# A change to a kernel

A Trainium2 kernel in raw Bass. Each change is traced through the code before it is run; then its result is given, and at the end why.

## The inputs

From the reference program:

~~~python
kernel_name = 'mk_seq_postln_d1_jaxref_r8_3904c6'
_drawn_inputs = setup_inputs
def setup_inputs(seed: int=0):
    np.random.seed(seed)
    _w = jnp.asarray
    def _L0_attn_setup():
        import jax, jax.numpy as jnp
        import numpy as np
        D_MODEL, N_HEADS, BATCH, SEQ = (128, 16, 2, 256)
        def get_freqs(seq, n_dim):
            inv_freq = 1.0 / 10000.0 ** (jnp.arange(0, n_dim, 2, dtype=jnp.float32) / n_dim)
            pos = jnp.arange(seq, dtype=jnp.float32)
            return pos[:, None] * inv_freq[None, :]
        def rope(x, freq):
            cos = jnp.cos(freq)[None, :, None, :]
            sin = jnp.sin(freq)[None, :, None, :]
            x1, x2 = (x[..., ::2], x[..., 1::2])
            r1 = x1 * cos - x2 * sin
            r2 = x1 * sin + x2 * cos
            return jnp.stack([r1, r2], axis=-1).reshape(x.shape)
        key = jax.random.key(seed)
        ks = jax.random.split(key, 5)
        w_scale = 0.01
        return {'x': jax.random.normal(ks[0], (BATCH, SEQ, D_MODEL), dtype=jnp.float32), 'qw': jax.random.normal(ks[1], (D_MODEL, D_MODEL), dtype=jnp.float32) * w_scale, 'kw': jax.random.normal(ks[2], (D_MODEL, D_MODEL), dtype=jnp.float32) * w_scale, 'vw': jax.random.normal(ks[3], (D_MODEL, D_MODEL), dtype=jnp.float32) * w_scale, 'ow': jax.random.normal(ks[4], (D_MODEL, D_MODEL), dtype=jnp.float32) * w_scale}
    _L0_attn_in = _L0_attn_setup()
    def _L0_ffn_setup():
        import jax, jax.numpy as jnp
        import numpy as np
        B, S, D, F, E, K = (4, 256, 128, 512, 4, 2)
        key = jax.random.key(seed)
        k = jax.random.split(key, 6)
        x = jax.random.normal(k[0], (B, S, D), jnp.float32)
        router_w = jax.random.normal(k[1], (D, E), jnp.float32) * D ** (-0.5)
        router_b = jnp.zeros((E,), jnp.float32)
        w1 = jax.random.normal(k[2], (E, D, F), jnp.float32) * 0.02
        w3 = jax.random.normal(k[3], (E, D, F), jnp.float32) * 0.02
        w2 = jax.random.normal(k[4], (E, F, D), jnp.float32) * 0.02
        return {'x': x, 'router_w': router_w, 'router_b': router_b, 'w1': w1, 'w3': w3, 'w2': w2}
    _L0_ffn_in = _L0_ffn_setup()
    _d = {'L0_attn_x': _L0_attn_in['x'], 'L0_attn_qw': _L0_attn_in['qw'], 'L0_attn_kw': _L0_attn_in['kw'], 'L0_attn_vw': _L0_attn_in['vw'], 'L0_attn_ow': _L0_attn_in['ow'], 'L0_ffn_router_w': _L0_ffn_in['router_w'], 'L0_ffn_router_b': _L0_ffn_in['router_b'], 'L0_ffn_w1': _L0_ffn_in['w1'], 'L0_ffn_w3': _L0_ffn_in['w3'], 'L0_ffn_w2': _L0_ffn_in['w2']}
    _x0 = _d['L0_attn_x']
    _d['L0_attn_x'] = jax.random.normal(jax.random.fold_in(jax.random.key(seed), 1), (2, 1024, 128), dtype=_x0.dtype)
    del _x0
    return _d
def setup_inputs(seed=0):
    import zlib
    import numpy as np
    out = dict(_drawn_inputs(seed))
    spreads = {'L0_ffn_router_b': (0.0, 0.8)}
    factors = {'L0_attn_qw': 8.0,
     'L0_attn_kw': 8.0,
     'L0_attn_vw': 8.0,
     'L0_attn_ow': 8.0,
     'L0_ffn_router_w': 8.0,
     'L0_ffn_w1': 6.408,
     'L0_ffn_w3': 6.392,
     'L0_ffn_w2': 6.372}
    for name, (base, spread) in spreads.items():
        noise = np.random.default_rng([zlib.crc32(name.encode()), seed]).standard_normal(out[name].shape)
        drawn = base * np.exp(spread * noise) if base else spread * noise
        out[name] = jnp.asarray(drawn.astype(out[name].dtype))
    for name, factor in factors.items():
        out[name] = (out[name] * factor).astype(out[name].dtype)
    return out
~~~

## The kernel

This version passes the check below. Parts that the changes do not touch are left out, as marked.

~~~python
from contextlib import ExitStack
import numpy as np
import concourse.bass as bass
from concourse import mybir
F32 = mybir.dt.float32
F32R = mybir.dt.float32r
BF16 = mybir.dt.bfloat16
ALU = mybir.AluOpType
ACT = mybir.ActivationFunctionType
AX = mybir.AxisListType
P = 128
B, S, D = 2, 1024, 128
H = 16
DH = D // H
E, F = 4, 512
T = B * S
EPS = 1e-5
GH = 4
QD = P // GH
NG = H // GH
GROUPS = B * NG
CH = 512
NC = S // CH
CHUNKS = T // CH
TI = CH // P
NB = CH // QD
KT = S // P
# ... lines 28 to 32 left out
UNITS = E * FT
S_UNITS = [(0, j, 0) for j in range(CH // QD)]
S_UNITS += [(1, j, half) for j in range(CH // QD, S // QD) for half in range(2)]
# ... lines 36 to 42 stand in the diff
NS = len(S_UNITS)
NT = len(T_UNITS)
SEG_S = [sum(u[0] == c for u in S_UNITS) for c in range(NC)]
# ... lines 46 to 62 stand in the diff
    t_units += [(u, 1) for u in T_UNITS[:T_END[0]]] if with_s else []
    def s_work(units):
        return sum(60 + min(CH, QD * (j + 1) - half * CH) for _, j, half in units)
    def t_work(units):
        return sum(60 + t_heads(c, kt) * (CH - t_off(c, kt)) for (c, kt, _), _ in units)
    plan = []
    done_s = 0
    if not with_t:
        for unit in s_units:
            if done_s in PROJ_AT:
                plan.append(("P", PROJ_FIRST + PROJ_AT.index(done_s)))
# ... lines 74 to 80 left out
    def pv(t):
        c, kt = T_TILES[t]
        return [("PV", c, kt)] + ([("OCOPY", c)] if kt == TI * (c + 1) - 1 else [])
    for x, ((c, kt, h), ahead) in enumerate(t_units):
        at = T_UNITS.index((c, kt, h)) + NT * ahead
        plan.append(("T", c, kt, h, ahead))
        if not with_s and at in C_AT:
# ... lines 88 to 100 left out
        if with_t and at == NORM0_AT:
            plan.append(("NORM", 0))
    assert done_s == len(s_units)
    if not with_s:
        for t in range(NPV):
            if T_END[t] + lag > NT:
                plan += pv(t)
        plan.append(("NORM", NC - 1))
    plan.append(("END",))
    uses = iter(range(len(plan)))
    return [(*step, next(uses)) if step[0] in ("MROWS", "NORM") else step for step in plan]
# ... lines 112 to 121 stand in the diff
STAT_STEP = Y_STEP + UNITS - FT + 1
VAR_STEP = RSTD_STEP = STAT_STEP + 1
Z_STEP = VAR_STEP + 1
HEAD = Z_STEP + 1 - UNITS
assert C_STEPS <= UNITS and Y_STEP + UNITS > Z_STEP
def transformer_block(nc, x_tok, x_feat, qw, kw, vw, ow, router_w, router_b, w_all,
                      cos_t, sin_t, ident_d, mask_d, tri_d, out):
    nc.disable_value_cache = True
    ctx = ExitStack()
    with ctx:
        def sb(name, shape, dt=F32):
# ... lines 133 to 140 stand in the diff
        ident = sb("ident", [P, P])
        tri = sb("tri", [P, 2, E * E])
        wqk = sb("wqk", [P, 4, D])
        wv, wo = sb("wv", [P, D]), sb("wo", [P, D])
        rw, rb = sb("rw", [P, E]), sb("rb", [P, E])
        xT = sb("xT", [P, T])
        x_res = sb("x_res", [P, T // P, D])
# ... lines 148 to 152 left out
        q_op = [sb(f"q_op{u}", [P, S // QD, GH, QD], F32R) for u in range(2)]
        k_op = [sb(f"k_op{u}", [P, S], F32R) for u in range(2)]
        v_op = [sb(f"v_op{u}", [P, KT, GH, QD]) for u in range(2)]
        num = sb("num", [P, PB, GH, CH])
        maxima = sb("maxima", [P, 2, S // QD])
        neg_max = [sb(f"neg_max{c}", [P, 2 * CH // QD]) for c in range(NC)]
        max_rows = [sb(f"max_rows{c}", [2 * CH // QD, P]) for c in range(NC)]
        o_sb = [sb(f"o_sb{c}", [P, CH]) for c in range(NC)]
# ... lines 161 to 165 left out
        causal, masked_s = resid, (mg_w, mg_t, x1_w)
# ... lines 167 to 179 left out
        y_sb, z_sb = (num[:, 2, i, :].rearrange("p (i d) -> p i d", i=TI) for i in range(2))
        ld_proj, ld_v, ld_res, ld_small = (sem(n) for n in ("ld_proj", "ld_v", "ld_res", "ld_small"))
        ld_tab = [sem(f"ld_tab{c}") for c in range(NC)]
        ld_x = [sem(f"ld_x{ch}") for ch in range(CHUNKS)]
        ld_w = sem("ld_w")
        zeros_stored = sem("zeros_stored")
        ops_filled = sem("ops_filled")
        q_loaded = [[sem(f"q_loaded{u}{c}") for c in range(NC)] for u in range(2)]
        k_loaded = [[sem(f"k_loaded{u}{c}") for c in range(NC)] for u in range(2)]
        v_laid = [sem(f"v_laid{u}") for u in range(2)]
        rot_ready, proj_ready, turned, roped_ready, hi_ready, lo_ready = (sem(n) for n in (
# ... lines 191 to 200 stand in the diff
        c_mg, c_mgt, c_mgs, c_y, c_var, c_rstd, c_x1, c_x1t, c_hi, c_log, c_lo, c_tanh, c_store, c_top = (
            sem(n) for n in ("c_mg", "c_mgt", "c_mgs", "c_y", "c_var", "c_rstd", "c_x1", "c_x1t",
                             "c_hi", "c_log", "c_lo", "c_tanh", "c_store", "c_top"))
        c_done, c_x1s = sem("c_done"), sem("c_x1s")
        f_ab, f_silu, f_hid, f_hi, f_lo, f_eo, f_tr, f_y = (sem(n) for n in (
            "f_ab", "f_silu", "f_hid", "f_hi", "f_lo", "f_eo", "f_tr", "f_y"))
        f_w2 = sem("f_w2")
        c_step, f_step = sem("c_step"), sem("f_step")
        f_var, f_rstd, f_z = sem("f_var"), sem("f_rstd"), sem("f_z")
        out_stored = sem("out_stored")
        block = ctx.enter_context(nc.Block())
        @block.sync
        def _(sp):
            sp.sem_inc(out_stored, 16)
            for w, i in ((qw, 0), (kw, 2)):
                sp.dma_start(wqk[:, i, :], w).then_inc(ld_proj, 16)
            for ch in range(CHUNKS):
                sp.dma_start(xT[:, ch * CH:(ch + 1) * CH], x_feat[:, ch * CH:(ch + 1) * CH]).then_inc(ld_x[ch], 16)
                if ch < NC:
                    cols = slice(ch * CH, (ch + 1) * CH)
                    sp.dma_start(cos_sb[:, cols], cos_t[:, cols]).then_inc(ld_tab[ch], 16)
                    sp.dma_start(sin_sb[:, cols], sin_t[:, cols]).then_inc(ld_tab[ch], 16)
                if ch == 0:
                    sp.dma_start(wv[:, :], vw).then_inc(ld_v, 16)
            sp.wait_ge(causal_cleared, 1)
            for dst, src in ((ident[:, :], ident_d), (causal[:, CH - QD:CH], mask_d)):
                sp.dma_start(dst, src).then_inc(ld_small, 16)
            sp.wait_ge(ops_filled, 1)
# ... lines 229 to 231 left out
            sp.wait_ge(ops_filled, 2)
# ... lines 233 to 244 left out
            def store(n):
                ch, is_k = divmod(n, 2)
                b, c = divmod(ch, NC)
                cols = slice(c * CH, (c + 1) * CH)
                heads = slice(b * H, (b + 1) * H)
                dram = k_dram if is_k else q_dram
                hi_at, lo_at = ((0, 2), 1) if is_k else ((0, 1), 2)
                sp.wait_ge(hi_ready, n + 1)
# ... lines 253 to 256 left out
                sp.wait_ge(lo_ready, n + 1)
# ... lines 258 to 260 left out
            def stored(chunks):
                for i in range(2):
                    sp.wait_ge(hilo_stored[i], 3 * 16 * chunks)
            for n in range(2 * NC):
                store(n)
                if n == 2 * NC - 2:
                    sp.wait_ge(zeros_stored, 16 * (1 + B))
# ... lines 268 to 273 left out
            for n in range(2 * NC, 2 * CHUNKS):
                store(n)
            sp.wait_ge(ops_filled, 3)
            for c in range(NC):
                load_q(1, 1, c)
                load_k(1, 1, c)
            stored(CHUNKS)
            for dst, src in ((wo[:, :], ow), (rw[:, :], router_w),
# ... lines 282 to 295 stand in the diff
                                max_rows[c][:, h * QD:(h + 1) * QD])\
                                .then_inc(rows_loaded[c], 16)
                    if not load:
                        continue
                    if step == ("T", 1, 0, 0, 0):
# ... lines 301 to 307 stand in the diff
                    if step == ("END",):
# ... lines 309 to 320 stand in the diff
                    .then_inc(out_stored, 16)
            sp.wait_ge(out_stored, 16 * CHUNKS + 16)
        @block.gpsimd
        def _(pool):
            for credit in (w_split,):
                pool.sem_inc(credit, 1)
            pool.memset(flat[0].bitcast(F32), 0.0).then_inc(ops_filled, 1)
            pool.memset(k_op[0][:, :].bitcast(F32), 1.0).then_inc(ops_filled, 1)
# ... lines 329 to 335 left out
            pool.memset(o_sb[NC - 1][:, :], 1.0).then_inc(ops_filled, 1)
            pool.memset(minus_half[:, :], -0.5).then_inc(ops_filled, 1)
            def lay_v(g, b, u):
                pool.tensor_copy(v_op[u][:, :, :, 0:DH],
                                 v_tok[:, bass.ds(b * KT, KT), bass.ds(g * GH * DH, GH * DH)]
                                 .rearrange("p k (h d) -> p k h d", h=GH)).then_inc(v_laid[u], 1)
            def stage(plan, n, u, split=False):
                for step in plan:
                    if plan is STEADY and step == ("T", 1, 1, 0, 0):
                        pool.wait_ge(pv_done, PB + NPV * n)
                        lay_v((n + 1) % NG, (n + 1) // NG, u)
                    if step[0] == "C":
                        between(0, step[1], first=True)
                    if step[0] != "T":
                        continue
                    _, c, kt, h, ahead = step
                    if kt >= TI * c and h + t_heads(c, kt) == GH:
                        t = T_TILES.index((c, kt))
                        off = t_off(c, kt)
                        pool.wait_ge(t_exped, TB + NT * (n + ahead) + T_END[t])
                        tile = num[:, t % PB, :, off:off + P]
# ... lines 357 to 363 stand in the diff
                            .then_inc(w_split, 1)
            pool.wait_ge(v_cleared, 4)
            pool.wait_ge(v_copied, CHUNKS)
            lay_v(0, 0, 0)
            stage(PROLOGUE, -1, 0)
            for i in range(0, GROUPS // 2 - 1):
                stage(STEADY, i * 2, 1, split=True)
                stage(STEADY, i * 2 + 1, 0, split=True)
            stage(STEADY, GROUPS - 2, 1)
            def between(ch, r, first=False):
# ... lines 374 to 399 left out
        def _(act):
            for credit in (c_hi, c_mgs, c_store, o_copied):
                act.sem_inc(credit, 1)
            act.wait_ge(ld_proj, 32)
            for i in (0, 2):
                pair = wqk[:, i, :].rearrange("p (n two) -> p n two", two=2)
                turn = wqk[:, i + 1, :].rearrange("p (n two) -> p n two", two=2)
                act.activation(turn[:, :, 0], pair[:, :, 1], ACT.Copy, scale=-1.0)
                act.activation(turn[:, :, 1], pair[:, :, 0], ACT.Copy).then_inc(rot_ready, 1)
# ... lines 409 to 415 stand in the diff
                act.wait_ge(roped_ready, n + 1)
                if n >= 2:
                    act.wait_ge(hilo_stored[n % 2], 3 * 16 * (n // 2))
                act.activation(rope_hi[:, n % 2, :].bitcast(F32R), roped[:, n % 2, :], ACT.Copy)\
# ... lines 420 to 422 left out
            act.sem_inc(t_exped, TB)
            def stage(plan, n, split=False):
                scale = float(DH) ** -0.5
                for step in plan:
                    if split and step == ("T", 0, 0, 0, 1):
                        act.wait_ge(ld_w, (n + 1) * 16)
                        act.activation(w_hi[:, bass.ds(n * PIECE, PIECE)], w_raw[:, :], ACT.Copy)\
                            .then_inc(w_hi_done, 1)
                    if step[0] == "T":
                        _, c, kt, h, ahead = step
                        k = NT * (n + ahead) + T_UNITS.index((c, kt, h))
                        t = NPV * ahead + T_TILES.index((c, kt))
                        off, heads = t_off(c, kt), t_heads(c, kt)
# ... lines 436 to 448 stand in the diff
            stage(PROLOGUE, -1)
            for i in range(0, GROUPS // 2 - 1):
                stage(STEADY, i * 2, split=True)
                stage(STEADY, i * 2 + 1, split=True)
            stage(STEADY, GROUPS - 2)
# ... lines 454 to 460 stand in the diff
                                   .rearrange("p g i r -> p i g r"), ACT.Copy).then_inc(c_mg, 1)
                if r == 1:
                    act.wait_ge(c_mgt, 1 + ch + 1)
                    act.wait_ge(c_y, 1 + ch)
                    act.activation(mg_t[:, :], turns[:, :], ACT.Copy).then_inc(c_mgs, 1)
                if r == 7:
                    act.wait_ge(c_x1t, 1 + ch + 1)
                    act.activation(x1_hi[:, bass.ds(ch * CH, CH)], turns[:, :], ACT.Copy).then_inc(c_hi, 1)
                if r == 8:
                    act.wait_ge(c_log, 1 + ch)
                    act.wait_ge(c_lo, 1 + ch + 1)
                    act.activation(x1_tw[:, :], turns[:, :], ACT.Copy).then_inc(c_x1s, 1)
# ... lines 473 to 480 left out
            def experts_hi(ch, n):
                if 1 <= n <= UNITS:
# ... lines 483 to 485 left out
                    act.activation(hid_hi[:, m % HB, :], hid[:, m % HB, :], ACT.Copy).then_inc(f_hi, 1)
            def experts_silu(ch, n):
                if n < UNITS:
                    act.wait_ge(f_ab, ch * UNITS + n + 1)
                    act.wait_ge(f_hid, ch * UNITS + n + 1)
                    act.activation(silu_sb[:, n % 2, :], bank[2 * (n % 2)][:, :], ACT.Silu).then_inc(f_silu, 1)
                if n >= EO_STEP and (n - EO_STEP) % FT == 0 and n < EO_STEP + UNITS:
# ... lines 493 to 495 left out
                    act.activation(eo_sb[:, e % 2, :], bank[4 + e % 2][:, :], ACT.Copy).then_inc(f_eo, 1)
            stage(LAST, GROUPS - 1)
            act.sem_inc(f_eo, 2)
# ... lines 499 to 514 left out
        def _(dve):
            for credit in (c_lo, c_done, c_x1, c_top, f_y, f_z):
                dve.sem_inc(credit, 1)
            steps = [0]
            def step_done(ins, looped=None):
# ... lines 520 to 526 stand in the diff
            for u in range(2):
                dve.memset(v_op[u][:, :, :, :], 0.0).then_inc(v_cleared, 1)
            dve.wait_ge(v_cleared, 2)
# ... lines 530 to 536 left out
                                  ALU.subtract).then_inc(lo_ready, 1)
            def rotate(n):
# ... lines 539 to 545 stand in the diff
                    if n >= 2:
                        dve.wait_ge(roped_ready, n - 1)
                    dve.tensor_tensor(by_cos[:, n % 2, :], bank[pair][:, :], cos_sb[:, cols], ALU.mult)
                    dve.tensor_tensor(by_sin[:, n % 2, :], bank[pair + 1][:, :], sin_sb[:, cols], ALU.mult)\
# ... lines 550 to 553 left out
                rotate(n)
            def split_max(s, c, chain):
# ... lines 556 to 562 stand in the diff
                    chain = chain + 1
                dve.tensor_scalar(neg_max[c][:, 0:m].bitcast(F32R), top_m, -1.0, None, ALU.mult).then_inc(dve_step, 1)
# ... lines 565 to 571 stand in the diff
                        _, c, j, half = step
# ... lines 573 to 588 stand in the diff
                            chain = chain + 1
                        if done == NS:
                            split_max(s, 1, chain)
                            chain = chain + 2
                    if step[0] == "P":
# ... lines 594 to 606 stand in the diff
                        dve.tensor_tensor(
# ... lines 608 to 624 stand in the diff
                    dve.bn_stats(stats[:, i, :], src(i)).then_inc(step_sem, 1)
            def variance(step_sem, chain, var_sem):
                for i in range(TI):
                    dve.wait_ge(step_sem, chain + (i + 1))
                    dve.bn_aggr(mv[:, i, :], stats[:, i, :]).then_inc(step_sem, 1)
                dve.wait_ge(step_sem, chain + 2 * TI)
                dve.tensor_scalar(veps[:, :], mv[:, :, 1], EPS, None, ALU.add).then_inc(var_sem, 1)
            def normalise(src, dst, done_sem):
                for i in range(TI):
                    ins = dve.tensor_scalar(dst(i), src(i), mv[:, i, 0:1], rstd[:, i:i + 1], ALU.subtract, ALU.mult)
                ins.then_inc(done_sem, 1)
            def between(ch, r, first=False):
                C_CHAIN = 1 + 2 * TI + 12
                turns = bank[0] if first else bank[7]
                def then(ins, k):
                    ins.then_inc(c_step, 1)
# ... lines 641 to 676 left out
                if r == 11:
# ... lines 678 to 682 left out
                    dve.scalar_tensor_tensor(logits[:, :, :], second[:, :].unsqueeze(2).broadcast_to([P, TI, E]), -0.5,
                                             logits[:, :, :], ALU.mult, ALU.add).then_inc(c_top, 1)
                if r == C_STEPS - 1:
# ... lines 686 to 689 left out
                    dve.tensor_tensor(gates[:, bass.ds(ch * TI, TI), :], gate_w[:, :, :], chosen[:, :, :],
                                      ALU.mult).then_inc(c_done, 1)
                    dve.wait_ge(c_done, 1 + 2 * ch + 2)
            def experts(ch, n):
                if n < UNITS:
                    dve.wait_ge(f_silu, ch * UNITS + n + 1)
                    dve.wait_ge(f_lo, ch * UNITS + n + 1)
                    dve.tensor_tensor(hid[:, n % HB, :], bank[2 * (n % 2) + 1][:, :], silu_sb[:, n % 2, :],
                                      ALU.mult).then_inc(f_hid, 1)
                if n >= Y_STEP and (n - Y_STEP) % FT == 0 and n < Y_STEP + UNITS:
# ... lines 700 to 705 left out
                    for i in range(TI):
                        before = y_sb[:, i, :] if e else \
                            x1[:, bass.ds(ch * TI + i, 1), :].rearrange("p i d -> p (i d)")
                        ins = dve.scalar_tensor_tensor(
                            y_sb[:, i, :], bank[6][:, i * D:(i + 1) * D],
                            gates[:, bass.ds(ch * TI + i, 1), e:e + 1].rearrange("p i e -> p (i e)"),
                            before, ALU.mult, ALU.add)
                    ins.then_inc(f_y, 1)
# ... lines 714 to 718 left out
                if n == Z_STEP:
                    dve.wait_ge(out_stored, ch * 16 + 16)
                    dve.wait_ge(f_rstd, ch + 1)
# ... lines 722 to 728 stand in the diff
                for n in range(HEAD, HEAD + UNITS):
                    if n >= UNITS:
# ... lines 731 to 736 left out
        def _(pe):
            for credit in (c_mgt, c_y, c_log, c_x1t):
                pe.sem_inc(credit, 1)
            pe.wait_ge(rot_ready, 2)
            def project(n):
                ch, is_k = divmod(n, 2)
                if n >= 2:
                    pe.wait_ge(turned, n - 1)
# ... lines 745 to 751 stand in the diff
                if ch == 0:
                    pe.wait_ge(ld_v, 16)
# ... lines 754 to 760 stand in the diff
                project(n)
                if n == PROJ_FIRST - 2:
# ... lines 763 to 769 stand in the diff
                def once(semaphore, value, key):
                    if key not in seen:
                        seen.add(key)
                        pe.wait_ge(semaphore, value)
                for step in plan:
                    if step[0] == "S":
                        _, c, j, half = step
                        k = S_UNITS.index((c, j, half))
                        once(q_loaded[u][c], turn_u * (16 * GH), ("q", c))
# ... lines 779 to 787 stand in the diff
                        else:
                            pe.wait_ge(turned, step[1])
                    if step[0] == "V":
# ... lines 791 to 796 stand in the diff
                        k = NT * (n + ahead) + T_UNITS.index((c, kt, h))
# ... lines 798 to 808 stand in the diff
                        off = t_off(c, kt)
                        once(v_laid[v], turn_v, "v")
                        if kt == 0:
                            pe.wait_ge(o_copied, 1 + NC * n + c)
                        pe.wait_ge(t_exped, TB + NT * n + T_END[t])
                        if kt >= TI * c:
                            pe.wait_ge(masked, NC * TI * n + kt + 1)
                        for h in range(GH):
                            ins = pe.matmul(o_bank[h * QD:(h + 1) * QD, off:CH], v_op[v][:, kt, h, :],
                                            num[:, t % PB, h, off:CH], start=kt == 0, stop=kt == TI * (c + 1) - 1,
                                            tile_position=(0, h * QD))
                        ins.then_inc(pv_done, 1)
                    if step[0] == "MROWS":
# ... lines 822 to 847 stand in the diff
                    pe.wait_ge(c_mg, ch + 1)
                    pe.wait_ge(c_top, 1 + ch)
                    for i in range(TI):
                        ins = pe.transpose(turns[:, i * P:(i + 1) * P], mg_w[:, i * P:(i + 1) * P], ident[:, :])
                    ins.then_inc(c_mgt, 1)
                if r == 1:
                    pe.wait_ge(c_mgs, 1 + ch + 1)
                    for i in range(TI):
                        ins = pe.matmul(turns[:, i * D:(i + 1) * D], mg_t[:, i * P:(i + 1) * P], wo[:, :],
                                        start=True, stop=True)
                    ins.then_inc(c_y, 1)
                if r == 6:
                    pe.wait_ge(c_x1, 1 + ch + 1)
                    for i in range(TI):
                        ins = pe.transpose(turns[:, i * P:(i + 1) * P], x1_w[:, i * P:(i + 1) * P], ident[:, :])
                    ins.then_inc(c_x1t, 1)
                if r == 8:
                    pe.wait_ge(c_x1s, ch + 1)
                    for i in range(TI):
                        ins = pe.matmul(turns[:, i * E:(i + 1) * E], x1_tw[:, i * P:(i + 1) * P], rw[:, :],
                                        start=True, stop=True)
                    ins.then_inc(c_log, 1)
            def experts(ch, n):
                if n < UNITS:
# ... lines 872 to 874 left out
                    for w in range(2):
                        at = slice(w * E * F + n * P, w * E * F + (n + 1) * P)
                        for k, (ws, xs) in enumerate(((w_hi, x1_hi), (w_hi, x1_lo), (w_lo, x1_hi))):
                            ins = pe.matmul(bank[2 * (n % 2) + w][:, :], ws[:, at], xs[:, bass.ds(ch * CH, CH)],
                                            start=k == 0, stop=k == 2)
                    ins.then_inc(f_ab, 1)
                if W2_LAG <= n < UNITS + W2_LAG:
# ... lines 882 to 886 left out
                    at = slice(2 * E * F + m * P, 2 * E * F + (m + 1) * P)
                    for k, (ws, hs) in enumerate(((w_hi, hid_hi), (w_hi, hid_lo), (w_lo, hid_hi))):
                        ins = pe.matmul(bank[4 + e % 2][:, :], ws[:, at], hs[:, m % HB, :],
                                        start=f == 0 and k == 0, stop=f == FT - 1 and k == 2)
                    ins.then_inc(f_w2, 1)
                if n >= TR_STEP and (n - TR_STEP) % FT == 0 and n < TR_STEP + UNITS:
                    e = (n - TR_STEP) // FT
                    pe.wait_ge(f_eo, ch * E + e + 1 + 2)
                    pe.wait_ge(f_y, 1 + ch * E + e)
                    for i in range(TI):
# ... lines 897 to 912 stand in the diff
                        experts(i + 1, n - UNITS)
                    experts(i, n)
# ... lines 915 to 917 left out
def kernel(**inputs):
# ... lines 919 to 921 left out
    tokens = x.reshape(T, D)
# ... lines 923 to 927 left out
    row = (np.arange(D) % DH) // 2
# ... lines 929 to 947 left out
~~~

## The check

Each version is built for the chip and then run in the instruction-level simulator with its race detector on. The run must end, and the outputs must be finite and agree with the reference within bounds. A version can fail by a data race, a semaphore race, a deadlock, NaN or inf, wrong values, a read of memory that it has not written, or a refusal by the build. The simulator fills memory that was never written with NaN and refuses most reads of bytes that still belong to an earlier tile. The race detector takes semaphore waits and drains, with what follows from them, as order. Queue order serves between TensorE's matmuls and transposes, except in the row-tile case below; on another engine it does not order a compute instruction's write after an earlier compute instruction's read, whatever the distance. It also counts as data races, when nothing orders them, two engines on one PSUM bank and 32-partition quadrant, reads included; two matmuls from different row tiles of one tiling mode into one bank and quadrant; and two Pool instructions in which different Q7 cores both read or both write the same 16 partitions, the cores being counted from each operand's start partition. A wait on an engine's compute instruction covers its earlier compute instructions. Most reads of SBUF or PSUM bytes last written under another tensor's name are refused, padding included.

## Change 1, to the kernel above

~~~diff
--- before.py
+++ after.py
@@ -36,7 +36,7 @@
 def t_off(c, kt):
     return P * max(0, kt - TI * c)
 def t_heads(c, kt):
-    return CH // (CH - t_off(c, kt))
+    return 2 if CH - t_off(c, kt) > CH // 2 else GH
 T_TILES = [(c, kt) for c in range(NC) for kt in range(TI * (c + 1))]
 T_UNITS = [(c, kt, h) for c, kt in T_TILES for h in range(0, GH, t_heads(c, kt))]
 T_END = [sum(u[:2] in T_TILES[:t + 1] for u in T_UNITS) for t in range(len(T_TILES))]
@@ -46,17 +46,18 @@
 SEG_T = [sum(u[0] == c for u in T_UNITS) for c in range(NC)]
 NPV = len(T_TILES)
 SB = 3
-TB = 3
+TB = 2
 HB = 4
 PB = 3
+WARM = 5
 C_STEPS = 15
-C_AT = [4 + (7 * r) // 3 for r in range(C_STEPS)]
+C_AT = [2 + 16 * r // 14 for r in range(C_STEPS)]
 PROJ_FIRST = 6
 PROJ_AT = (6, 14, 20)
 V_AT = (10, 17, 19)
-S_LATE, S_EARLY = 0, 3
-MROWS_AT, NORM_AT, MROWS0_AT, NORM0_AT = 5, 9, 18, 21
-PV_LAG, PV_LAG_LAST = 3, 6
+S_LATE, S_EARLY = 0, 2
+MROWS_AT, NORM_AT, MROWS0_AT, NORM0_AT = 2, 4, 9, 11
+PV_LAG, PV_LAG_LAST = 2, 3
 def stage_plan(with_s, with_t):
     s_units = S_UNITS if with_s else []
     t_units = [(u, 0) for u in T_UNITS[T_END[0]:]] if with_t else []
@@ -112,10 +113,18 @@
 PROLOGUE = stage_plan(True, False)
 STEADY = stage_plan(True, True)
 LAST = stage_plan(False, True)
-SMALL_0 = sum(x[0] in ("MROWS", "NORM") for x in PROLOGUE)
 SMALL = sum(x[0] in ("MROWS", "NORM") for x in STEADY)
+STAGES = [PROLOGUE] + [STEADY] * (GROUPS - 1) + [LAST]
+JOBS = [(s, step) for s, plan in enumerate(STAGES) for step in plan if step[0] in ("S", "MROWS", "NORM")]
+JOB = {x: i for i, x in enumerate(JOBS)}
+NJOBS = len(JOBS)
+LAST_JOBS = sum(s < GROUPS for s, _ in JOBS)
+def last_norm(s, c):
+    at = [JOB[x] for x in JOBS if x[1][:2] == ("NORM", c) and x[0] <= s
+          and (x[0] < s or STAGES[s].index(x[1]) < STAGES[s].index(("OCOPY", c)))]
+    return at[-1] + 1 if at else 0
 PIECE = 3 * E * F // (GROUPS - 2)
-assert NS % SB == 0 and NPV % PB == 0
+assert NPV % PB == 0
 W2_LAG = 3
 EO_STEP = FT - 1 + W2_LAG
 TR_STEP = Y_STEP = EO_STEP + 1
@@ -133,8 +142,15 @@
             return ctx.enter_context(nc.sbuf_tensor(name, shape, dt))
         def sem(name):
             return ctx.enter_context(nc.semaphore(name))
-        bank = [ctx.enter_context(nc.psum_tensor(f"bank{i}", [P, CH], F32)) for i in range(8)]
-        s_bank, t_bank, o_bank, small_bank = bank[0:3], bank[3:6], bank[6], bank[7]
+        def ps(name, *banks):
+            return ctx.enter_context(nc.psum_tensor(name, [P, *banks, CH], F32))
+        low = [ps(f"bank{i}") for i in range(2)]
+        t_bank = [ps(f"t_bank{i}", 2) for i in range(TB)]
+        o_bank, small_bank = ps("o_bank"), ps("small_bank")
+        bank = [*low, *(t[:, i, :] for t in t_bank for i in range(2)), o_bank, small_bank]
+        job_bank = [low[0], low[1], small_bank]
+        def ring(s, step):
+            return small_bank if s == GROUPS else job_bank[JOB[s, step] % SB]
         q_dram = nc.dram_tensor("q_scratch", (B * H, QROWS, S), F32).ap()
         k_dram = nc.dram_tensor("k_scratch", (B * H, QD, S), F32).ap()
         cos_sb, sin_sb = sb("cos_sb", [P, S]), sb("sin_sb", [P, S])
@@ -191,10 +207,10 @@
             "rot_ready", "proj_ready", "turned", "roped_ready", "hi_ready", "lo_ready"))
         hilo_stored = [sem(f"hilo_stored{i}") for i in range(2)]
         v_proj, v_cleared, v_copied = (sem(n) for n in ("v_proj", "v_cleared", "v_copied"))
-        s_ready, s_reduced = sem("s_ready"), sem("s_reduced")
+        job_ready, job_read = sem("job_ready"), sem("job_read")
         t_ready, t_exped = sem("t_ready"), sem("t_exped")
         masked, pv_done, o_copied = sem("masked"), sem("pv_done"), sem("o_copied")
-        max_split, small_ready, small_read = sem("max_split"), sem("small_ready"), sem("small_read")
+        max_split = sem("max_split")
         rows_loaded = [sem(f"rows_loaded{c}") for c in range(NC)]
         dve_step = sem("dve_step")
         w_split, w_hi_done, causal_cleared = sem("w_split"), sem("w_hi_done"), sem("causal_cleared")
@@ -282,14 +298,14 @@
                              (tri[:, :, :], tri_d), (rb[:, :], router_b.partition_broadcast(P))):
                 sp.dma_start(dst, src).then_inc(ld_small, 16)
             sp.dma_start(x_res[:, :, :], x_tok.rearrange("(t p) d -> p t d", p=P)).then_inc(ld_res, 16)
-            def stage(plan, s, u, small, load=False):
+            def stage(plan, s, u, load=False):
                 n = s - 1
                 v = 1 - u
                 for step in plan:
                     if step[0] == "MROWS":
                         _, c, use = step
                         to = u if (c == 0 or plan is PROLOGUE) else v
-                        sp.wait_ge(small_read, small + use + 1)
+                        sp.wait_ge(job_read, SB + JOB[s, step] + 1)
                         for h in range(GH):
                             sp.dma_start(
                                 q_op[to][h * QD + KROWS:h * QD + QROWS, c * NB:(c + 1) * NB, h, :].bitcast(F32),
@@ -301,7 +317,7 @@
                         sp.wait_ge(t_ready, NT * n + SEG_T[0])
                         load_q(s + 1, v, 0)
                     if step == ("T", 1, TI, 0, 0):
-                        sp.wait_ge(t_ready, NT * n + SEG_T[0] + TI * GH)
+                        sp.wait_ge(t_ready, NT * n + T_END[2 * TI - 1])
                         load_k(s + 1, v, 0)
                         sp.wait_ge(w_split, 1 + n)
                         sp.dma_start(w_raw[:, :], w_all[:, bass.ds(n * PIECE, PIECE)]).then_inc(ld_w, 16)
@@ -309,12 +325,8 @@
                         sp.wait_ge(t_ready, NT * n + NT)
                         load_q(s + 1, v, 1)
                         load_k(s + 1, v, 1)
-            stage(PROLOGUE, 0, 0, 0)
-            for i in range(0, GROUPS // 2 - 1):
-                stage(STEADY, i * 2 + 1, 1, i * (2 * SMALL) + SMALL_0, load=True)
-                stage(STEADY, i * 2 + 2, 0, i * (2 * SMALL) + SMALL_0 + SMALL, load=True)
-            stage(STEADY, GROUPS - 1, 1, SMALL_0 + (GROUPS - 2) * SMALL)
-            stage(LAST, GROUPS, 0, SMALL_0 + (GROUPS - 1) * SMALL)
+            for s, plan in enumerate(STAGES):
+                stage(plan, s, s % 2, load=0 < s < GROUPS - 1)
             for ch in range(0, CHUNKS):
                 sp.wait_ge(f_z, 1 + ch + 1)
                 sp.dma_start(out[bass.ds(ch * CH, CH), :].rearrange("(t p) d -> p t d", p=P), z_sb[:, :, :])\
@@ -357,7 +369,7 @@
                         pool.affine_select(out=tile, in_=tile, compare_op=ALU.is_ge, fill=0.0, base=0,
                                            pattern=[[0, GH], [1, P]], channel_multiplier=-1)\
                             .then_inc(masked, 1)
-                    if split and step == ("T", 0, 0, GH - 1, 1):
+                    if split and step == ("T", 0, 0, GH - 2, 1):
                         pool.wait_ge(w_hi_done, n + 1)
                         pool.tensor_tensor(w_lo[:, bass.ds(n * PIECE, PIECE)], w_raw[:, :],
                                            w_hi[:, bass.ds(n * PIECE, PIECE)].bitcast(F32), ALU.subtract)\
@@ -409,7 +421,7 @@
             def copy_v(ch):
                 act.wait_ge(v_proj, ch + 1)
                 act.activation(v_tok[:, ch * TI:(ch + 1) * TI, :].rearrange("p k d -> p (k d)"),
-                               bank[3][:, :], ACT.Copy).then_inc(v_copied, 1)
+                               bank[2][:, :], ACT.Copy).then_inc(v_copied, 1)
             for n in range(2 * CHUNKS):
                 if n in (PROJ_FIRST - 1, PROJ_FIRST + 1):
                     copy_v((n - PROJ_FIRST + 1) // 2)
@@ -436,13 +448,14 @@
                         act.wait_ge(t_ready, k + 1)
                         if h == 0:
                             act.wait_ge(pv_done, NPV * n + t + 1)
-                        act.activation(num[:, t % PB, h:h + heads, off:CH],
-                                       t_bank[k % TB][:, 0:heads * (CH - off)].rearrange("p (h t) -> p h t", h=heads),
+                        act.activation(num[:, t % PB, h:h + heads, off:CH].rearrange("p (k i) t -> p i k t", i=2),
+                                       t_bank[k % TB][:, :, 0:heads // 2 * (CH - off)]
+                                       .rearrange("p i (k t) -> p i k t", t=CH - off),
                                        ACT.Exp, scale=scale).then_inc(t_exped, 1)
                     if step[0] == "OCOPY":
                         c = step[1]
                         act.wait_ge(pv_done, PB + NPV * n + (TI if c == 0 else NPV))
-                        act.wait_ge(small_ready, SMALL_0 + SMALL * n + (2 if c == NC - 1 else 0))
+                        act.wait_ge(job_ready, last_norm(n + 1, c))
                         act.activation(o_sb[c][:, :], o_bank[:, :], ACT.Copy).then_inc(o_copied, 1)
                     if step[0] == "C":
                         between(0, 0, 0, step[1], first=True)
@@ -454,7 +467,7 @@
             def between(ch, b, c, r, first=False):
                 turns = bank[0] if first else bank[7]
                 if r == 0:
-                    act.wait_ge(small_read, SMALL_0 + (GROUPS - first) * SMALL)
+                    act.wait_ge(job_read, SB + (LAST_JOBS if first else NJOBS))
                     act.wait_ge(c_mgt, 1 + ch)
                     act.activation(mg_w[:, :].rearrange("p (i g r) -> p i g r", i=TI, g=NG),
                                    merged[:, bass.ds(b * NG + 1, NG), bass.ds(c * TI, TI), :]
@@ -520,7 +533,7 @@
                 steps[0] += 1
                 ins.then_inc(dve_step, 1)
                 dve.wait_ge(dve_step, steps[0])
-            dve.sem_inc(s_reduced, SB)
+            dve.sem_inc(job_read, SB)
             dve.sem_inc(f_hid, 2)
             dve.sem_inc(f_lo, HB)
             dve.memset(causal[:, 0:CH - QD], 0.0).then_inc(causal_cleared, 1)
@@ -539,7 +552,7 @@
                 if n < 2 * CHUNKS:
                     c = n // 2 % NC
                     cols = slice(c * CH, (c + 1) * CH)
-                    pair = 4 + 2 * (n % 2)
+                    pair = 3 + 2 * (n % 2)
                     if n in (0, 2):
                         dve.wait_ge(ld_tab[n // 2], 32)
                     dve.wait_ge(proj_ready, n + 1)
@@ -556,7 +569,7 @@
                 m = CH // QD
                 js = slice(c * m, (c + 1) * m)
                 top_m = maxima[:, 0, js]
-                dve.wait_ge(s_reduced, SB + NS * s + sum(SEG_S[:c + 1]))
+                dve.wait_ge(job_read, SB + JOB[s, ("S", *S_UNITS[sum(SEG_S[:c + 1]) - 1])] + 1)
                 if c > 0:
                     dve.tensor_tensor(top_m, maxima[:, 0, js], maxima[:, 1, js], ALU.max).then_inc(dve_step, 1)
                     dve.wait_ge(dve_step, chain + 1)
@@ -565,7 +578,7 @@
                 dve.wait_ge(dve_step, chain + 1)
                 dve.scalar_tensor_tensor(neg_max[c][:, m:2 * m].bitcast(F32R), top_m, -1.0, neg_max[c][:, 0:m],
                                          ALU.mult, ALU.subtract).then_inc(max_split, 1)
-            def stage(plan, s, chain, small):
+            def stage(plan, s, chain):
                 done = 0
                 for step in plan:
                     if step[0] == "S":
@@ -573,16 +586,17 @@
                         k = S_UNITS.index((c, j, half))
                         lo = half * CH
                         width = min(CH, QD * (j + 1) - lo)
-                        dve.wait_ge(s_ready, NS * s + k + 1)
+                        job = JOB[s, step]
+                        dve.wait_ge(job_ready, job + 1)
                         if QD * (j + 1) - lo <= CH:
                             if k == 0 and plan is PROLOGUE:
                                 dve.wait_ge(ld_small, 16 * 2)
-                            dve.tensor_tensor_reduce(masked_s[k % SB][:, 0:width], s_bank[k % SB][:, 0:width],
+                            dve.tensor_tensor_reduce(masked_s[job % SB][:, 0:width], ring(s, step)[:, 0:width],
                                                      causal[:, CH - width:CH], 1.0, LOWEST, ALU.add, ALU.max,
-                                                     maxima[:, half, j:j + 1]).then_inc(s_reduced, 1)
+                                                     maxima[:, half, j:j + 1]).then_inc(job_read, 1)
                         else:
-                            dve.tensor_reduce(maxima[:, half, j:j + 1], s_bank[k % SB][:, 0:width], AX.X, ALU.max)\
-                                .then_inc(s_reduced, 1)
+                            dve.tensor_reduce(maxima[:, half, j:j + 1], ring(s, step)[:, 0:width], AX.X, ALU.max)\
+                                .then_inc(job_read, 1)
                         done += 1
                         if done == SEG_S[0]:
                             split_max(s, 0, chain)
@@ -594,13 +608,13 @@
                         rotate(step[1])
                     if step[0] == "MROWS":
                         _, c, use = step
-                        dve.wait_ge(small_ready, small + use + 1)
-                        dve.tensor_copy(max_rows[c][:, :], small_bank[0:2 * CH // QD, 0:P]).then_inc(small_read, 1)
+                        dve.wait_ge(job_ready, JOB[s, step] + 1)
+                        dve.tensor_copy(max_rows[c][:, :], ring(s, step)[0:2 * CH // QD, 0:P]).then_inc(job_read, 1)
                     if step[0] == "NORM":
                         _, c, use = step
                         slot = s - 1 if c == NC - 1 and use < SMALL - 1 else s
-                        view = small_bank[:, :].rearrange("p (i h r) -> p i h r", i=TI, h=GH)
-                        dve.wait_ge(small_ready, small + use + 1)
+                        view = ring(s, step)[:, :].rearrange("p (i h r) -> p i h r", i=TI, h=GH)
+                        dve.wait_ge(job_ready, JOB[s, step] + 1)
                         dve.reciprocal(rden[:, :, :], view[:, :, :, DH]).then_inc(dve_step, 1)
                         dve.wait_ge(dve_step, chain + 1)
                         chain = chain + 1
@@ -608,17 +622,14 @@
                             merged[:, bass.ds(slot, 1), c * TI:(c + 1) * TI, :]
                             .rearrange("p g i (h d) -> p (g i) h d", h=GH),
                             view[:, :, :, 0:DH], rden[:, :, :].unsqueeze(3).broadcast_to([P, TI, GH, DH]),
-                            ALU.mult).then_inc(small_read, 1)
+                            ALU.mult).then_inc(job_read, 1)
                     if step[0] == "C":
                         between(0, step[1], first=True)
             CHAIN_0, CHAIN = 3, 3 + NC
             base = steps[0]
-            stage(PROLOGUE, 0, base, 0)
-            for i in range(0, GROUPS // 2 - 1):
-                for u in range(2):
-                    stage(STEADY, i * 2 + (1 + u), i * (2 * CHAIN) + (base + CHAIN_0 + u * CHAIN),
-                          i * (2 * SMALL) + (SMALL_0 + u * SMALL))
-            stage(STEADY, GROUPS - 1, base + CHAIN_0 + (GROUPS - 2) * CHAIN, SMALL_0 + (GROUPS - 2) * SMALL)
+            stage(PROLOGUE, 0, base)
+            for s in range(1, GROUPS):
+                stage(STEADY, s, base + CHAIN_0 + (s - 1) * CHAIN)
             last_base = base + CHAIN_0 + (GROUPS - 1) * CHAIN
             def statistics(src, step_sem):
                 for i in range(TI):
@@ -722,7 +733,7 @@
                     normalise(lambda i: y_sb[:, i, :], lambda i: z_sb[:, i, :], f_z)
             dve.wait_ge(ld_small, 16 * 6)
             dve.wait_ge(ld_res, 16)
-            stage(LAST, GROUPS, last_base, SMALL_0 + (GROUPS - 1) * SMALL)
+            stage(LAST, GROUPS, last_base)
             for n in range(HEAD):
                 experts(0, n)
             for i in range(0, CHUNKS - 1):
@@ -745,7 +756,7 @@
                 if not is_k:
                     pe.wait_ge(ld_x[ch], 16)
                 for turn in range(2):
-                    ins = pe.matmul(bank[4 + 2 * (n % 2) + turn][:, :], wqk[:, 2 * is_k + turn, :],
+                    ins = pe.matmul(bank[3 + 2 * (n % 2) + turn][:, :], wqk[:, 2 * is_k + turn, :],
                                     xT[:, ch * CH:(ch + 1) * CH], start=True, stop=True)
                 ins.then_inc(proj_ready, 1)
             def project_v(ch):
@@ -754,7 +765,7 @@
                 else:
                     pe.wait_ge(v_copied, ch)
                 for i in range(TI):
-                    ins = pe.matmul(bank[3][:, i * D:(i + 1) * D],
+                    ins = pe.matmul(bank[2][:, i * D:(i + 1) * D],
                                     xT[:, ch * CH + i * P:ch * CH + (i + 1) * P], wv[:, :], start=True, stop=True)
                 ins.then_inc(v_proj, 1)
             for n in range(PROJ_FIRST + 1):
@@ -763,7 +774,7 @@
                     project_v(0)
             pe.wait_ge(ld_small, 16 * 2)
             pe.sem_inc(pv_done, PB)
-            def stage(plan, s, u, turn_u, turn_v, small):
+            def stage(plan, s, u, turn_u, turn_v):
                 n = s - 1
                 v = 1 - u
                 seen = set()
@@ -779,9 +790,9 @@
                         once(k_loaded[u][half], turn_u * 16, ("k", half))
                         lo = half * CH
                         width = min(CH, QD * (j + 1) - lo)
-                        pe.wait_ge(s_reduced, NS * s + k + 1)
-                        pe.matmul(s_bank[k % SB][:, 0:width], q_op[u][:, j, :, :].rearrange("p h q -> p (h q)"),
-                                  k_op[u][:, lo:lo + width], start=True, stop=True).then_inc(s_ready, 1)
+                        pe.wait_ge(job_read, JOB[s, step] + 1)
+                        pe.matmul(ring(s, step)[:, 0:width], q_op[u][:, j, :, :].rearrange("p h q -> p (h q)"),
+                                  k_op[u][:, lo:lo + width], start=True, stop=True).then_inc(job_ready, 1)
                     if step[0] == "P":
                         if step[1] + 1 < 2 * CHUNKS:
                             project(step[1] + 1)
@@ -791,6 +802,8 @@
                         project_v(step[1])
                     if plan is PROLOGUE and step == ("T", 0, 0, 0, 1):
                         pe.wait_ge(v_copied, CHUNKS)
+                        for i in range(WARM):
+                            pe.matmul(t_bank[0][:, i % 2, :], wqk[:, i % 2, :], xT[:, 0:CH], start=True, stop=True)
                     if step[0] == "T":
                         _, c, kt, h, ahead = step
                         w = u if ahead else v
@@ -798,11 +811,15 @@
                         off, heads = t_off(c, kt), t_heads(c, kt)
                         once(rows_loaded[c], (n + ahead + 1) * (16 * GH), ("m", c, ahead))
                         pe.wait_ge(t_exped, k + 1)
-                        pe.matmul(t_bank[k % TB][:, 0:heads * (CH - off)].rearrange("p (h j q) -> p h j q", h=heads, q=QD),
-                                  k_op[w][:, kt * P:(kt + 1) * P],
-                                  q_op[w][:, c * NB + off // QD:(c + 1) * NB, h:h + heads, :]
-                                  .rearrange("p j h q -> p h j q"), start=True, stop=True)\
-                            .then_inc(t_ready, 1)
+                        for i in range(heads):
+                            head = h + i
+                            rows = slice(head * QD, (head + 1) * QD)
+                            at = i // 2 * (CH - off)
+                            ins = pe.matmul(t_bank[k % TB][:, i % 2, at:at + CH - off].rearrange("p (j q) -> p j q", q=QD),
+                                            k_op[w][rows, kt * P:(kt + 1) * P],
+                                            q_op[w][rows, c * NB + off // QD:(c + 1) * NB, head, :],
+                                            start=True, stop=True, tile_position=(head * QD, 0))
+                        ins.then_inc(t_ready, 1)
                     if step[0] == "PV":
                         _, c, kt = step
                         t = kt + (TI if c > 0 else 0)
@@ -822,26 +839,24 @@
                         _, c, use = step
                         g = s if (c == 0 or plan is PROLOGUE) else n
                         pe.wait_ge(max_split, NC * g + c + 1)
-                        pe.wait_ge(small_read, small + use)
-                        pe.transpose(small_bank[0:2 * CH // QD, 0:P], neg_max[c][:, :], ident[:, :])\
-                            .then_inc(small_ready, 1)
+                        pe.wait_ge(job_read, JOB[s, step] + (SB if s == GROUPS else 1))
+                        pe.transpose(ring(s, step)[0:2 * CH // QD, 0:P], neg_max[c][:, :], ident[:, :])\
+                            .then_inc(job_ready, 1)
                     if step[0] == "NORM":
                         _, c, use = step
                         mine = c == 0 or use == SMALL - 1
                         pe.wait_ge(o_copied, 1 + NC * n + ((c + 1) if mine else 0))
-                        pe.wait_ge(small_read, small + use)
+                        pe.wait_ge(job_read, JOB[s, step] + (SB if s == GROUPS else 1))
                         for i in range(TI):
-                            ins = pe.transpose(small_bank[:, i * P:(i + 1) * P], o_sb[c][:, i * P:(i + 1) * P],
+                            ins = pe.transpose(ring(s, step)[:, i * P:(i + 1) * P], o_sb[c][:, i * P:(i + 1) * P],
                                                ident[:, :])
-                        ins.then_inc(small_ready, 1)
+                        ins.then_inc(job_ready, 1)
                     if step[0] == "C":
                         between(0, step[1] - 1, first=True)
-            stage(PROLOGUE, 0, 0, 1, 0, 0)
+            stage(PROLOGUE, 0, 0, 1, 0)
             pe.wait_ge(ops_filled, 5)
-            for i in range(0, GROUPS // 2 - 1):
-                stage(STEADY, i * 2 + 1, 1, i + 1, i + 1, i * (2 * SMALL) + SMALL_0)
-                stage(STEADY, i * 2 + 2, 0, i + 2, i + 1, i * (2 * SMALL) + (SMALL_0 + SMALL))
-            stage(STEADY, GROUPS - 1, 1, GROUPS // 2, GROUPS // 2, SMALL_0 + (GROUPS - 2) * SMALL)
+            for s in range(1, GROUPS):
+                stage(STEADY, s, s % 2, s // 2 + 1, (s + 1) // 2)
             def between(ch, r, first=False):
                 turns = bank[0] if first else bank[7]
                 if r == 0:
@@ -897,16 +912,16 @@
                         ins = pe.transpose(bank[6][:, i * P:(i + 1) * P], eo_sb[:, e % 2, i * P:(i + 1) * P],
                                            ident[:, :])
                     ins.then_inc(f_tr, 1)
-            pe.wait_ge(s_reduced, SB + NS * GROUPS)
+            pe.wait_ge(job_read, SB + LAST_JOBS)
             pe.wait_ge(w_split, 1 + GROUPS - 2)
             pe.wait_ge(ld_small, 16 * 6)
-            stage(LAST, GROUPS, 0, 0, GROUPS // 2, SMALL_0 + (GROUPS - 1) * SMALL)
+            stage(LAST, GROUPS, 0, 0, GROUPS // 2)
             pe.wait_ge(c_top, 2)
             pe.sem_inc(f_w2, HB)
             pe.sem_inc(f_tr, 2)
             for n in range(HEAD):
                 experts(0, n)
-            pe.wait_ge(small_read, SMALL_0 + GROUPS * SMALL)
+            pe.wait_ge(job_read, SB + NJOBS)
             for i in range(0, CHUNKS - 1):
                 for n in range(HEAD, HEAD + UNITS):
                     if n >= UNITS:
~~~

### Trace

1. The diff, hunk by hunk.
- `t_heads`: 2 heads per T unit when the width exceeds 256, else GH = 4.
- Constants: TB 3→2, WARM = 5, new C_AT, S_EARLY, MROWS/NORM positions and PV lags.
- JOBS/JOB/NJOBS/LAST_JOBS/last_norm: one numbering for S, MROWS and NORM.
- PSUM: `low` (2 banks), `t_bank` 2 × [P, 2, CH], `o_bank`, `small_bank`; `ring` picks a bank per job.
- Semaphores: job_ready/job_read replace s_ready/s_reduced/small_ready/small_read.
- SP: MROWS wait, the load_k wait at T_END[7], one Python loop over stages.
- Pool: the split cue moves to h = GH-2.
- ACT: copy_v reads bank 2; the exp view becomes "p i k t"; the OCOPY wait uses last_norm; `between` waits job_read.
- DVE: job_read credit of SB; projection pair at bank 3; S, MROWS and NORM read the ring.
- PE: projections in banks 3–6, V in bank 2; WARM matmuls; per-head row-tiled T matmuls; ring waits.

2. Unit counts. For c=0, kt=0..3 give widths 512, 384, 256, 128, so heads are 2, 2, 4, 4 and units 2, 2, 1, 1: six. For c=1, kt=0..3 give 2 units each (8), then 2, 2, 1, 1: fourteen. NT = 20, T_END[0] = 2 and T_END[7] = 14. The cues ("T",0,0,2,1), ("T",1,0,0,0) and ("T",1,4,0,0) all name existing units. C_AT runs from 2 to 18 with no repeats, since 16r//14 never repeats for r = 0..14; LAST starts at unit 2. The cues hold.

3. PSUM space: 1+1+2+2+1+1 = 8 banks. In the `bank` list, t_bank[0] is bank 2,3 and t_bank[1] is bank 4,5; o_bank is 6 and small_bank is 7. Eight fit. Per-matmul output: 512 columns for WARM and wide T; for 4 heads, at = 0 or 256, width 256 ends at 512. No single matmul crosses a bank.

4. Does the job ring overrun? DVE gives a credit of 3. Job 0 waits job_read ≥ 1, job 3 waits ≥ 4, which is credit plus job 0's read; the slot of job 3 is job 0's slot. A middle job, 60, waits ≥ 61, so jobs 0..57 are read. In LAST, `JOB[s, step] + SB` means every earlier job is read, which the single small_bank needs. DVE waits job_ready ≥ job+1 before each read. Both engines follow plan order, so the numbering is consistent. masked_s[job % 3] is reused only after PE passed the same read wait and DVE passed job_ready. The ring closes.

5. Can the merged counters block? PE's MROWS waits max_split, and DVE's split_max waits job_read for the last S job of the segment, an earlier job. NORM waits o_copied, and ACT's OCOPY waits job_ready for a NORM placed before it in the plan by last_norm's index test. The printed waits point backwards. The lines of stage_plan that place S, MROWS and OCOPY are partly left out, so no cycle is shown and its absence is not proved in full.

6. Projection against ring and T banks. Projections n use banks 3,4 or 5,6; V uses 2; jobs in the prologue use 0, 1, 7. These are disjoint. PROJ steps carry 6, 7, 8; for 7 and 8 PE takes `pe.wait_ge(turned, step[1])`, so turned ≥ 8 is held before T if those steps precede it. V copies are covered by `pe.wait_ge(v_copied, CHUNKS)`. WARM's five matmuls write banks 2,3 full-array, and the operands wqk and xT are loaded. Later T units with start=True overwrite them. No read of WARM results exists, since the exp waits t_ready.

7. T unit against its reader. With TB = 2 and t_exped credited by 2, unit k waits ≥ k+1, so exp k-2 is done before t_bank[k % 2] is written again. k = 0 passes at once; k = 2 needs exp 0. The exp waits t_ready ≥ k+1, raised on the last matmul of the unit. Reader and writer are ordered, given that matmuls complete in program order.

8. Values of a T unit. PE puts head h+i in bank i % 2 at column block i // 2. ACT's output view "p (k i) t -> p i k t" sends (i, k) to head h+2k+i. With heads = 4, i = 3 is bank 1, block 1, head h+3: equal. The 32-row contraction at rows head*QD matches the S product's per-head packing; the left-out fill lines are not needed for this mapping. Operands and tile row both start at 0/32/64/96, and output starts at partition 0 with column tile 0. Legal.

9. Order inside one T unit. Is anything between two heads that share a bank? The loop is:
`ins = pe.matmul(t_bank[k % TB][:, i % 2, at:at + CH - off]..., tile_position=(head * QD, 0))`.
For heads = 2: i=0 goes to bank slot 0 with row tile 0 (or 64), i=1 to slot 1 with row tile 32 (or 96). Separate banks, fine. The next unit in the same t_bank is held back by t_exped, which implies completion of the first one.

10. For heads = 4, take the first such unit, (c=0, kt=2, h=0): off = 256, width 256, k = 4, so t_bank[0], banks 2 and 3.
- i=0: bank 2, columns 0:256, row tile 0, partitions 0–127.
- i=1: bank 3, columns 0:256, row tile 32.
- i=2: bank 2, columns 256:512, row tile 64, partitions 0–127.
- i=3: bank 3, columns 256:512, row tile 96.
i=0 and i=2 are the same 32x128 tiling mode, different row tiles, same bank, all four quadrants. No wait lies between them; the only increment is `ins.then_inc(t_ready, 1)` after the loop. Does TensorE queue order serve? The Trainium skill's PSUM page says that TensorE writes from different row tiles of one tiling mode into one bank and quadrant collide, with an error at four or more fp32 columns, and that software must synchronise them. Disjoint columns do not help, since the conflict is per bank and quadrant. The check excludes queue order across row tiles as well. i=1 and i=3 repeat the fault in bank 3. The same holds for (0,3), (1,6) and (1,7) in every group.

11. Was this present before? The removed matmul contracted all 128 rows at once for all heads, one row tile, so no such pair existed. The other tiled matmuls, PV at `tile_position=(0, h * QD)`, use different column tiles and quadrants of o_bank with one row position; they do not meet the rule.

12. Weighing. Legality, PSUM space, the ring counts and the exp mapping hold on the printed lines. The unordered row-tile pair occurs on every schedule at each four-head unit, beginning with the first group's (0, 2) tile. The forecast is a data race on a PSUM bank, met before any output could be compared. A deadlock from unseen plan lines is the lesser risk.

Verdict before the run: it fails with a data race (chance of passing: 5 in 100).

### Result

The version failed with a data race.

~~~text
PsumBankConflict: PSUM bank conflict (core 0): PE WRITE(t_bank0) and the earlier PE WRITE(t_bank0) both use PSUM bank 2, partitions 0-31, and nothing orders them: the earlier instruction is PE instruction #108 and engine PE is only synchronized with PE instructions through #98. PSUM collision: two Tensor Engine matmuls from different row tiles (stationary operands at SBUF partitions 0 and 64, tiling mode 32x128) write the same PSUM bank quadrant (partitions 0-127 and 0-127) without ordering. The PE array runs different row tiles of one tiling mode concurrently; on trn2 this is NRT error 1004 (PSUM_COLLISION) at 4 or more fp32 columns per matmul and silently wrong sums at 1-2 columns.
Prior Instruction I-3576 :  PE Matmult wait:S[t_exped]>=5 out=[dt.float32@t_bank0_set:[[1024, 128], [1, 256]]] in=[dt.float32r@q_op0_set+1024:[[4096, 32], [128, 8], [1, 32]], dt.float32r@k_op0_set+256:[[1024, 32], [1, 128]]] start_tensor_calc=True stop_tensor_calc=True tile_size=(32, 128) tile_position=(0, 0) 
Current Instruction I-3578 :  PE Matmult out=[dt.float32@t_bank0_set+256:[[1024, 128], [1, 256]]] in=[dt.float32r@q_op0_set+263232:[[4096, 32], [128, 8], [1, 32]], dt.float32r@k_op0_set+65792:[[1024, 32], [1, 128]]] start_tensor_calc=True stop_tensor_calc=True tile_size=(32, 128) tile_position=(64, 0) 
~~~

## Trying a fix

Step 10 found it: the message's bank 2 and tile positions (0, 0) and (64, 0) are i=0 and i=2 of unit k = 4. A repair must complete the first pair before i=2 and i=3; a dedicated semaphore does so for every four-head unit and leaves all counts alone.

~~~diff
--- before.py
+++ after.py
@@ -212,4 +212,5 @@
         masked, pv_done, o_copied = sem("masked"), sem("pv_done"), sem("o_copied")
         max_split = sem("max_split")
+        pair_done = sem("pair_done")
         rows_loaded = [sem(f"rows_loaded{c}") for c in range(NC)]
         dve_step = sem("dve_step")
@@ -775,4 +776,5 @@
             pe.wait_ge(ld_small, 16 * 2)
             pe.sem_inc(pv_done, PB)
+            pairs = [0]
             def stage(plan, s, u, turn_u, turn_v):
                 n = s - 1
@@ -820,4 +822,8 @@
                                             q_op[w][rows, c * NB + off // QD:(c + 1) * NB, head, :],
                                             start=True, stop=True, tile_position=(head * QD, 0))
+                            if heads == GH and i == 1:
+                                pairs[0] += 1
+                                ins.then_inc(pair_done, 1)
+                                pe.wait_ge(pair_done, pairs[0])
                         ins.then_inc(t_ready, 1)
                     if step[0] == "PV":
~~~

The wait on i=1 covers i=0 as well, so both banks are free of pending writes when i=2 and i=3 start. PE alone raises and awaits pair_done, each increment before its wait, so no cycle arises; t_ready still counts once per unit. The change drops four semaphores for two, so one more should fit. The remaining risk is a fault behind this first stop, in left-out plan lines or the job ring in later stages. Chance of passing: 82 in 100.

The patched version passed the check.

The run confirms that the patched version passes the whole check; it was not run on a chip. The patch cures the fault: `pe.wait_ge(pair_done, pairs[0])` puts a completed pair before the next matmuls into both banks. It gives up the overlap between heads 0 and 1 and heads 2 and 3 of a four-head unit, slightly more than needed, since i = 2 needs only i = 0 and i = 3 only i = 1. The sentence before the run that a repair must complete the whole first pair before i = 2 was therefore too strict. Two heads stay unordered within each pair, in separate banks.

## Why change 1 failed

The PSUM page of the Trainium skill gives the rule: different row tiles of one tiling mode must not write one bank and quadrant at the same time, and software has to order them. Disjoint columns do not help, and queue order does not serve there. Before the change, one matmul contracted all 128 rows for all the heads of a unit, so there was a single row tile.

The fault is not only the check's: the skill page reports error 1004 at four or more fp32 columns, and each of these matmuls has at least 128. This kernel on a chip: not run.

The trace in hindsight. The forecast of the trace was right. Step 10 decided it, by naming the unit, the banks and the pair of heads before the run. Step 9 correctly cleared the two-head units, whose heads use separate banks.

Step 5 left a possible cycle open because lines of `stage_plan` are left out, and step 6 assumed that the projection steps precede T. The patched version keeps the merged counters and the plan and passed, which settles both doubts for the check. Step 8 rested partly on the left-out loads and fills for the per-head rows. The failing run stopped before any output was compared; the patched version keeps the same bank layout and exp view, and its outputs agreed with the reference.

To carry over. When a full-height matmul is split into row tiles, list for each unit which bank every row tile writes: two different row tiles of one tiling mode that write one bank and quadrant need an order between them from a semaphore wait or a drain, even at disjoint columns and on the same queue.
